# A change to a kernel

A Trainium2 kernel in raw Bass. Each change is traced through the code before it is run; then its result is given, and at the end why.

## The inputs

From the reference program:

~~~python
kernel_name = 'mk_adj_resnorm_d4_adj_r2_c8e243'
~~~

The reference program's inputs, by name, type and shape:

~~~text
x: float32 [4096, 64]
adj: float32 [4096, 4096]
L0_gnn_W: float32 [64, 64]
L0_gnn_b: float32 [64]
L1_gnn_W: float32 [64, 128]
L2_gnn_W: float32 [64, 64]
L2_gnn_Theta: float32 [64, 64]
L2_gnn_Wq: float32 [64, 64]
L2_gnn_bq: float32 [64]
L2_gnn_Wv: float32 [64, 64]
L2_gnn_bv: float32 [64]
L3_gnn_weight: float32 [64, 64]
L3_gnn_bias: float32 [64]
~~~

## The kernel

This version passes the check below. Parts that the changes do not touch are left out, as marked.

~~~python
import concourse.bass as bass
from concourse import mybir
from contextlib import ExitStack, contextmanager
import numpy as np
F32 = mybir.dt.float32
BF16 = mybir.dt.bfloat16
I32 = mybir.dt.int32
I16 = mybir.dt.int16
ALU = mybir.AluOpType
ACT = mybir.ActivationFunctionType
AX = mybir.AxisListType
P = 128
N = 4096
F = 64
NB = N // P
# ... lines 16 to 26 left out
ONE_EXPONENT_B = 2 ** 7
THETAS = [0.000244 + (1.0 - float(np.exp(-0.1 * it))) * (0.0003 - 0.000244) for it in range(2)]
class Step:
    def __init__(self, n, k, it, unroll, seq):
        self.n, self.k, self.it, self.unroll, self.seq = n, k, it, unroll, seq
        self.block = seq[n] if it is None else n + (seq[k] - k)
    def back(self, by):
        return Step(self.n - by, self.k - by, self.it, self.unroll, self.seq)
    def turn(self, slots, resident=0):
        before = len([m for m in range(resident, self.k) if (self.k - m) % slots == 0])
        return before if self.it is None else self.it * (self.unroll // slots) + before
def row_blocks(e, unroll, lead, body, seq=range(32)):
    groups = (NB - lead) // unroll
    assert lead + groups * unroll == NB
    assert len({seq[n] - n for n in range(lead, NB)}) == 1
    for n in range(lead):
        body(Step(n, n, None, unroll, seq))
    with e.Fori(0, groups) as it:
        for u in range(unroll):
            body(Step(it * unroll + (lead + u), lead + u, it, unroll, seq))
def last_step(n, seq=range(32)):
    return Step(n, n, None, 1, seq)
def wait(e, sem, value):
    if isinstance(value, int) and value <= 0:
        return
    e.wait_ge(sem, value)
def build(nc, d):
    ctx = ExitStack()
    with ctx:
        def sb(name, shape, dt=F32):
            return ctx.enter_context(nc.sbuf_tensor(name, shape, dt))
        ps = ctx.enter_context(nc.psum_tensor("ps", [P, 8, BANK], F32))
        res = sb("res", [P, NB, F])
        moved_block = sb("moved_block", [P, N])[:, :]
        moved = moved_block[:, 0:HALF].rearrange("p (n f) -> p n f", f=F)
        curT = moved_block[:, HALF:N]
        xw = sb("xw", [P, NB, F])
        spare = sb("spare", [P, 2, NB, F])
        cur = spare[:, 0, :, :]
        tmp = spare[:, 1, :, :]
        spare_block = spare[:, :, :, :].rearrange("p s n f -> p (s n f)")
        accT = sb("accT", [P, HALF])
        rows = sb("rows", [P, 2 * BANK])
        edgeT = sb("edgeT", [P, HALF])
        q2 = sb("query_twice", [P, N])
        x2 = sb("node_twice", [P, N])
        tally = edgeT[:, :].bitcast(BF16)
        stage = sb("stage", [P, 8, F])
        ident = sb("ident", [P, P])
        centre_w = sb("centre_w", [P, P])
        ident_b = sb("ident_b", [P, P], BF16)
        comp_b = sb("comp_b", [P, NB], BF16)
        ones = sb("ones", [P, 1])
        zeros_b = sb("zeros_b", [P, BANK], BF16)
        after_b = sb("after_b", [P, P], BF16)
        neg_ident_b = sb("neg_ident_b", [P, P], BF16)
        start_bias = sb("start_bias", [P, 1])
        less_one_exponent = sb("less_one_exponent", [P, 1])
        twice = sb("twice", [P, 7, P])
        w0, w1s, w1n, wq, wv, w2, w3 = (twice[:, i, :] for i in range(7))
        theta = sb("theta", [P, F])
        bv = sb("bv", [P, F])
        bq8 = sb("bq8", [P, 1])
        b0 = sb("b0", [P, 1])
        b3 = sb("b3", [P, 1])
        st = {n: sb(n, [P, NB]) for n in ("mean", "var", "std", "rdeg", "struct", "norm", "rnorm", "comp", "feat",
                                          "dv", "score", "node")}
        st["conn"], st["refuse"] = st["rdeg"], st["std"]
# ... lines 95 to 105 stand in the diff
        agg = [xw[:, 16 * s:16 * s + 16, :] for s in range(2)]
        stream = sb("stream", [P, 6, N])
        slot = [*(stream[:, s, :] for s in range(6)), q2[:, :], x2[:, :]]
        Hp = nc.dram_tensor("pruned", (NB, P, N), F32, kind="Internal").ap()
        starts_kept = nc.dram_tensor("row_starts", (P, N), BF16, kind="Internal").ap()
        def by_rows(m):
            return m.rearrange("(n p) c -> n p c", p=P)
        adj_b, adjT_b = by_rows(d["adj"]), by_rows(d["adjT"])
        @contextmanager
        def phase(name, ahead=()):
            made = list(ahead)
            def sem(n):
                s = nc.alloc_semaphore(f"{name}_{n}")
                made.append(s)
                return s
            with nc.Block() as block:
                yield block, sem
            nc.clear_and_free_semaphores(made)
            nc.all_engine_barrier()
        def loads_ahead(name):
            return [nc.alloc_semaphore(f"{name}_row_block_loaded{s}") for s in range(8)]
        nat4 = ps[:, 0:4, :].rearrange("p b (k f) -> p (b k) f", f=F)
        nat4b = ps[:, 4:8, :].rearrange("p b (k f) -> p (b k) f", f=F)
        fold4 = ps[:, 0:4, :].rearrange("p b c -> p (b c)")
        fold4b = ps[:, 4:8, :].rearrange("p b c -> p (b c)")
        def per_node(a):
            return a[:, :].unsqueeze(2).to_broadcast([P, NB, F])
        def per_node_part(a, k):
            return part(a, k).unsqueeze(2).to_broadcast([P, QB, F])
        def per_feature(a, blocks=NB):
            return a[:, :].unsqueeze(1).to_broadcast([P, blocks, F])
        def even_odd(a):
            return a.rearrange("p (c h q) -> p h c q", h=2, q=P)
# ... lines 139 to 161 left out
        def rows_to_columns(bank, before=lambda half: None):
# ... lines 163 to 272 left out
        def edge_products(sem, src, v_done, with_starts=False):
# ... lines 274 to 342 left out
            def make_starts(half):
                def make(act):
                    act.wait_ge(starts_counted, half + 1)
                    for c in range(4):
                        nc.scalar.activation(bank_of(tally, 4 * half + c).bitcast(I16), ps[:, c, :], ACT.Relu,
                                             bias=start_bias[:, :], scale=-float(ONE_EXPONENT_B))\
# ... lines 349 to 356 left out
        def edge_pass(block, sem, src, begun):
# ... lines 358 to 378 left out
            loaded = [*begun]
            places = (2, 3, 7, 6, 0, 1, 4, 5)
# ... lines 381 to 385 left out
            def _(sp):
                for n in range(8, NB):
                    sp.wait_ge(used, tenant(n)[-1] + 1)
                    sp.dma_start(slot[places[place(n)]], adj_b[n]).then_inc(loaded[place(n)], 16)
# ... lines 390 to 393 left out
            def _(pe):
# ... lines 395 to 397 left out
                for n in range(NB):
                    pe.wait_ge(loaded[place(n)], 16 * (len(tenant(n)) + 1))
                    if n % 8 == 0:
                        pe.wait_ge(v_taken, n // 8 + 1)
                    edge_block(n, slot[places[place(n)]]).then_inc(used, 1)
# ... lines 403 to 420 left out
        def two_halves(s):
            return slot[s].rearrange("p (n c) -> p n c", n=2)
# ... lines 423 to 446 left out
        SLOTS = 8
# ... lines 448 to 478 left out
        with phase("front") as (block, sem):
# ... lines 480 to 485 left out
            loaded = [sem(f"tile_loaded{s}") for s in range(SLOTS)]
# ... lines 487 to 517 left out
            def first_arrival(m):
                return loaded[m % SLOTS], 16 * (m // SLOTS + 1)
            def second_arrival(t):
                return loaded[t % SLOTS], 16 * (2 * TILES // SLOTS + t // SLOTS)
            def edge_arrival(n):
                return loaded[edge_place(n)], 16 * (4 * TILES // SLOTS - 1 + len(edge_tenant(n)) + 1)
            @block.sync
            def _(sp):
# ... lines 526 to 530 left out
                for m in range(2 * TILES):
# ... lines 532 to 534 left out
                    sp.dma_start(two_halves(m % SLOTS), pair_half(*first_tile(m))).then_inc(loaded[m % SLOTS], 16)
                for t in range(RESIDENT, 2 * TILES):
                    sp.wait_ge(used, 2 * TILES + t - SLOTS + 1)
                    sp.wait_ge(added, added_second[t - SLOTS])
                    sp.dma_start(two_halves(t % SLOTS), pair_half(*second_tile(t))).then_inc(loaded[t % SLOTS], 16)
                for n in range(NB):
# ... lines 541 to 545 left out
                    sp.dma_start(slot[edge_place(n)], adj_b[n]).then_inc(loaded[edge_place(n)], 16)
# ... lines 547 to 563 left out
            def _(pe):
# ... lines 565 to 573 left out
                def column_sums(src, half):
                    for e in range(2):
                        for c in range(4):
                            last = nc.tensor.matmul(ps[32 * c:32 * c + 1, 4 + half, :], ones[:, :],
# ... lines 578 to 657 left out
                for n in range(NB):
# ... lines 659 to 661 left out
                    edge_block(n, slot[edge_place(n)]).then_inc(used, 1)
# ... lines 663 to 697 left out
            def _(dve):
# ... lines 699 to 702 left out
                do(v.memset(ones[:, :], 1.0))
# ... lines 704 to 718 left out
                def count_tile(src, half, done, first):
                    counts = tally[:, HALF * half:HALF * half + HALF]
                    for e in range(2):
                        wait(dve, added, done - 2 + e)
# ... lines 723 to 755 left out
                for m in range(2 * TILES):
# ... lines 757 to 761 left out
                    else:
                        wait(dve, added, added_first[m] - 1)
                        if half in copied:
                            step = v.tensor_tensor(spare_block, slot[m % SLOTS], spare_block, ALU.add)
                        else:
# ... lines 767 to 769 left out
                            step = v.tensor_copy(spare_block, slot[m % SLOTS])
# ... lines 771 to 826 left out
        def global_softmax_scalar(act, sems):
            act.wait_ge(sems["bias_ready"], 1)
            nc.scalar.activation(st["score"][:, :], st["score"][:, :], ACT.Exp, bias=gl["gneg"][:, :],
                                 accum_out=gl["gsum"][:, :]).then_inc(sems["part_sum"], 1)
        starts = moved[:, :, :].rearrange("p n f -> p (n f)").bitcast(BF16)
        def half_blocks(m):
            half, k = divmod(m, HB)
            pair = adjT_b[NB - 2 - 2 * k:NB - 2 * k]
            return pair.rearrange("n p c -> p n c")[:, :, HALF * half:HALF * half + HALF]
        def two_half_blocks(s):
            return slot[(2, 3, 7, 0, 1, 4)[s]].rearrange("p (n c) -> p n c", n=2)
        SOFT = ("part_max", "all_max", "bias_ready", "part_sum", "all_sum")
        SL3 = 3
        CHUNK = 2 * BANK
        NC = N // CHUNK
        held = [*(stream[:, s, :] for s in range(3)), spare_block, moved_block]
        prod = [stream[:, 3 + s, :] for s in range(3)]
        def score_products(pe, t, scores_ready, chunk_used, stationary, operands):
            for c in range(NC):
                if t.n == 0:
                    pe.wait_ge(*operands[c])
                slot = (NC * t.k + c) % SL3
                wait(pe, chunk_used, t.n * NC + (c - 2))
                rows_n = slice(P * t.block, P * t.block + P)
                for h in range(2):
                    last = nc.tensor.matmul(ps[:, 2 * slot + h, :], stationary[F * h:F * h + F, rows_n],
                                            bank_of(edgeT[F * h:F * h + F, :], c), start=True, stop=True)
                last.then_inc(scores_ready, 1)
        def column_sums_begin():
            for half in range(2):
                nc.tensor.matmul(ps[:, 6 + half, :], zeros_b[:, 0:P], zeros_b[:, :],
                                 start=True, stop=False, skip_group_check=True)
        def take_all_rows(copy, half):
            return copy(rows[:, BANK * half:BANK * half + BANK], ps[:, 6 + half, :])
        def add_column_sums(w, src):
            for half in range(2):
                for g in range(4):
# ... lines 864 to 871 stand in the diff
                    between()
                dve.wait_ge(scores_ready, t.n * NC + (c + 1))
# ... lines 874 to 889 stand in the diff
                sem(n) for n in ("last_fold_ready", "last_fold_taken", "support_ready", "support_taken"))
            chain = sem("last_step")
            decay_ready, cleaned, weighed, summed, sup_split = (
                sem(n) for n in ("decay_ready", "decay_cleaned", "edges_weighed", "unit_summed", "support_split"))
            acc_taken, out_made, out_stored = sem("acc_taken"), sem("out_made"), sem("out_stored")
            out_norm = LayerNorm(lambda n: sem("out_" + n))
            SL, QC = 6, 4
            units = 2 * NB
            loaded, starts_loaded = next_ahead[0:SL], next_ahead[SL]
            clean = q2[:, 0:HALF]
            weight = [q2[:, HALF:N].bitcast(BF16)[:, HALF * i:HALF * i + HALF] for i in range(2)]
            support = [stream[:, 5, :].bitcast(BF16)[:, HALF * i:HALF * i + HALF].rearrange("p (n f) -> p n f", f=F)
                       for i in range(3)]
            @block.sync
            def _(sp):
                for m in range(SL, NB):
                    sp.wait_ge(weighed, 2 * QC * (m - SL + 1))
                    sp.dma_start(two_half_blocks(m % SL), half_blocks(m)).then_inc(loaded[m % SL], 16)
                for k in range(4):
                    sp.wait_ge(out_made, k + 1)
                    sp.dma_start(part(d["out"], k), part(cur, k)).then_inc(out_stored, 16)
                sp.wait_ge(out_stored, 64)
            @block.scalar
            def _(act):
                def clean_unit(u):
                    for c in range(QC):
                        act.wait_ge(decay_ready, QC * u + c + 1)
                        nc.scalar.activation(bank_of(clean, c).bitcast(I32), ps[:, c, :].bitcast(I32), ACT.Relu,
                                             bias=less_one_exponent[:, :], scale=1.0).then_inc(cleaned, 1)
                def take_fold(j):
                    act.wait_ge(fold_ready, j + 1)
                    nc.scalar.copy(bank_of(curT, TURN[j]), ps[:, 4 + j, :]).then_inc(fold_taken, 1)
                def take_support(j):
# ... lines 923 to 944 left out
            def _(dve):
# ... lines 946 to 954 left out
                for u in range(units):
                    m = u // 2
                    if u % 2 == 0:
                        dve.wait_ge(loaded[m % SL], 16 * (m // SL + 1))
                    wait(dve, summed, u - 1)
# ... lines 960 to 974 left out
                dve.wait_ge(summed, units)
# ... lines 976 to 982 left out
            def _(pe):
                def begin(half):
                    for c in range(QC):
                        wait(pe, cleaned, half * QC * (NB - 1) + half * (c + 1))
# ... lines 987 to 1028 left out
                for u in range(units):
# ... lines 1030 to 1041 left out
                    last.then_inc(summed, 1)
                pe.wait_ge(acc_taken, 4)
                project(nat4, accT, centre_w, out_norm.centred)
        for it in range(2):
            th = THETAS[it]
            last_it = it == 1
            with phase(f"i{it}_attend") as (block, sem):
                HELD = 5
                loaded = [sem(f"block_loaded{s}") for s in range(HELD)]
                scores_ready, chunk_used, max_ready = sem("scores_ready"), sem("chunk_used"), sem("max_ready")
                seen = sem("scores_seen")
                exp_done, rz_ready, summed = sem("exp_done"), sem("rz_ready"), sem("block_summed")
                edge_low, edge_high = sem("edge_low_taken"), sem("edge_high_taken")
                seq = [*((28, 29, 26, 27) if last_it else (26, 27, 28, 29)), 30, 31, *range(26)]
                R, LEAD = 3, 8
# ... lines 1057 to 1059 left out
                        nc.vector.tensor_copy(bank_of(edgeT, k), bank_of(fold4b, k)).then_inc(edge_low, 1)
                @block.scalar
                def _(act):
                    for k in (2, 3):
                        nc.scalar.copy(bank_of(edgeT, k), bank_of(fold4b, k)).then_inc(edge_high, 1)
                @block.sync
                def _(sp):
                    for n in range(R, NB):
                        wait(sp, chunk_used, (n - (HELD - 1)) * NC)
                        sp.dma_start(held[n % HELD], adj_b[seq[n]]).then_inc(loaded[n % HELD], 16)
                @block.tensor
                def _(pe):
                    def column_sum(t):
                        s = t.k % SL3
                        pe.wait_ge(rz_ready, t.n + 1)
                        add_column_sums(rz[:, s:s + 1], prod[s]).then_inc(summed, 1)
                    def body(t):
                        score_products(pe, t, scores_ready, chunk_used, q2,
                                       ((edge_low, 1), (edge_low, 2), (edge_high, 1), (edge_high, 2)))
                        if t.n == 0:
                            column_sums_begin()
                        if t.n >= 2:
                            column_sum(t.back(2))
                    for n in range(NB):
                        body(last_step(n, seq))
                    column_sum(last_step(NB - 2, seq))
                    column_sum(last_step(NB - 1, seq))
                @block.vector
                def _(dve):
                    def reciprocal(t):
                        s = t.k % SL3
                        dve.wait_ge(exp_done, t.n + 1)
                        nc.vector.reciprocal(rz[:, s:s + 1], zsum[:, s:s + 1]).then_inc(rz_ready, 1)
                    def body(t):
# ... lines 1094 to 1107 stand in the diff
                comp_ready, mask_ready, masked = sem("comp_ready"), sem("mask_ready"), sem("nodes_masked")
                comp_sems = {n: sem("comp_" + n) for n in SOFT}
                @block.scalar
                def _(act):
                    take_all_rows(nc.scalar.copy, 1).then_inc(high_taken, 1)
                    global_softmax_scalar(act, comp_sems)
                @block.gpsimd
                def _(pool):
                    global_softmax_pool(pool, comp_sems)
                @block.tensor
                def _(pe):
                    rows_to_columns(0, lambda half: pe.wait_ge((rows_taken, high_taken)[half], 1))\
                        .then_inc(att_ready, 1)
                    pe.wait_ge(comp_ready, 1)
                    for c in range(HB):
                        for h in range(2):
                            b = 2 * c + h
                            last = nc.tensor.matmul(fold4b[F * h:F * h + F, P * c:P * c + P],
                                                    comp_b[:, b:b + 1].to_broadcast([P, F]), ident_b[:, :],
                                                    start=True, stop=True)
                        if c % 4 == 3:
                            last.then_inc(mask_ready, 1)
                @block.vector
                def _(dve):
                    v = nc.vector
                    do = Chain(dve, chain)
                    take_all_rows(v.tensor_copy, 0).then_inc(rows_taken, 1)
                    do(v.tensor_scalar(st["score"][:, :], st["struct"][:, :], 0.5, None, ALU.mult))
                    dve.wait_ge(att_ready, 1)
                    do(v.tensor_scalar(st["mean"][:, :], columns(0), 0.5 / N, None, ALU.mult))
                    do(v.tensor_tensor(st["score"][:, :], st["mean"][:, :], st["score"][:, :], ALU.add))
                    global_softmax_vector(dve, do, comp_sems)
                    do(v.tensor_scalar(st["comp"][:, :], st["score"][:, :], th, None, ALU.is_ge))
                    v.tensor_copy(comp_b[:, :], st["comp"][:, :]).then_inc(comp_ready, 1)
                    do(v.tensor_scalar(st["refuse"][:, :], st["comp"][:, :], -REFUSE, REFUSE, ALU.mult, ALU.add))
                    do(v.tensor_tensor(st["feat"][:, :], st["norm"][:, :], st["comp"][:, :], ALU.mult))
                    do(v.tensor_scalar(st["feat"][:, :], st["feat"][:, :], FEAT_FLOOR, None, ALU.max))
                    for k in range(4):
# ... lines 1146 to 1160 stand in the diff
                moved_ready, deg_floor, deg_root = sem("moved_ready"), sem("deg_floor"), sem("deg_root")
                node_chain = sem("node_step")
                node_sems = {n: sem("node_" + n) for n in SOFT}
                chunk_loaded = [sem(f"chunk_loaded{s}") for s in range(3)]
                gathered, turned, aggT_taken, agg_turned, agg_scaled, scattered = (
                    sem(n) for n in ("gathered", "turned", "gathered_taken", "aggregate_turned",
                                     "aggregate_scaled", "scattered"))
                msg_taken, out_ready, out_taken = sem("msg_taken"), sem("out_ready"), sem("out_taken")
                next_ahead = [sem(f"last_layer_loaded{s}") for s in range(7)] if last_it else loads_ahead(f"i{it + 1}_edge")
                norm = LayerNorm(sem) if last_it else None
                chunk_slot = [spare_block, slot[6], slot[7]]
                groups, CH = 8, 4
                by_place = accT[:, :].rearrange("p (m q r) -> p q m r", q=4, r=32)
                turned_pair = [stream[:, 2 * y:2 * y + 2, :].rearrange("p s n -> p (s n)") for y in range(3)]
                def first_row(c):
                    return (24 + 8 * c) % NB
# ... lines 1177 to 1183 stand in the diff
                        g, c = divmod(x, CH)
                        rows_c = slice(first_row(c), first_row(c) + 8)
                        sp.dma_start(chunk_slot[x % 3].rearrange("p (n j) -> p n j", n=8),
# ... lines 1187 to 1202 stand in the diff
                            load_chunk(0)
                        if n == 29:
                            wait_stored(19)
                            load_chunk(1)
                    wait_stored(27)
                    sp.wait_ge(scores_ready, NB * NC)
                    load_chunk(2)
                    wait_stored(NB)
                    for x in range(3, groups * CH):
                        sp.wait_ge(gathered, x - 2)
                        sp.wait_ge(turned, x - 2)
                        load_chunk(x)
                    if last_it:
                        sp.wait_ge(gathered, groups * CH)
                        sp.dma_start(starts, starts_kept).then_inc(next_ahead[6], 16)
                    if last_it:
                        sp.wait_ge(scattered, groups - 1)
                        for m in range(3):
                            if m == 2:
                                sp.wait_ge(turned, groups * CH - 2)
                            sp.dma_start(two_half_blocks(m), half_blocks(m)).then_inc(next_ahead[m], 16)
                        sp.wait_ge(scattered, groups)
                        for m in range(3, 6):
                            sp.dma_start(two_half_blocks(m), half_blocks(m)).then_inc(next_ahead[m], 16)
                    else:
                        sp.wait_ge(scattered, groups - 1)
                        for n, s in ((0, 2), (1, 3)):
                            sp.dma_start(slot[s], adj_b[n]).then_inc(next_ahead[n], 16)
                        for n, s, x in ((2, 7, groups * CH - 3), (3, 6, groups * CH - 1)):
                            assert chunk_slot[x % 3] is slot[s]
                            sp.wait_ge(gathered, x + 1)
                            sp.wait_ge(turned, x + 1)
                            sp.dma_start(slot[s], adj_b[n]).then_inc(next_ahead[n], 16)
                        sp.wait_ge(scattered, groups)
                        for n, s in ((4, 0), (5, 1), (6, 4), (7, 5)):
                            sp.dma_start(slot[s], adj_b[n]).then_inc(next_ahead[n], 16)
                @block.tensor
# ... lines 1240 to 1246 stand in the diff
                        if t.n == 0:
                            column_sums_begin()
                        if t.n >= 2:
                            column_sum(t.back(2))
                    for n in range(NB):
                        body(last_step(n, seq))
                    column_sum(last_step(NB - 2, seq))
                    column_sum(last_step(NB - 1, seq))
                    pe.wait_ge(chunk_used, NB * NC)
                    rows_to_columns(5, lambda half: pe.wait_ge(rows_ready, half + 1)).then_inc(deg_ready, 1)
                    def gather(x):
                        g, c = divmod(x, CH)
                        if g == 0:
                            pe.wait_ge(moved_ready, c + 1)
                        src = chunk_slot[x % 3].rearrange("p (n j) -> p n j", n=8)
                        pe.wait_ge(chunk_loaded[x % 3], 16 * (x // 3 + 1))
                        if c == 0:
                            wait(pe, aggT_taken, g - 1)
                        if x == CH:
                            pe.wait_ge(copies_taken, 1)
                        for k in range(8):
                            h = k % 2
                            last = nc.tensor.matmul(ps[F * h:F * h + F, 4 + g % 2, :],
                                                    natural_block(moved, first_row(c) + k), src[:, k, :],
                                                    start=c == 0 and k < 2, stop=c == CH - 1 and k >= 6,
                                                    skip_group_check=True)
                        last.then_inc(gathered, 1)
                    def aggregate(g):
                        pe.wait_ge(aggT_taken, g + 1)
                        wait(pe, agg_scaled, 16 * g)
                        for b in range(16):
                            for q in range(4):
                                last = nc.tensor.matmul(
# ... lines 1280 to 1286 left out
                            if b % 4 == 0:
                                pe.wait_ge(agg_scaled, 16 * g + b + 4)
                            for h in range(2):
                                src = turned_pair[(2 * g + h) % 3].rearrange("p (n b r) -> p n b r", n=16, r=32)
                                for q in range(4):
                                    r = slice(32 * q, 32 * q + 32)
                                    last = nc.tensor.matmul(ps[F * h:F * h + F, q, :], agg[g % 2][r, b, :],
                                                            src[r, :, b, :], start=g == 0 and b == 0,
                                                            stop=g == groups - 1 and b == 15, skip_group_check=True)
                        last.then_inc(scattered, 1)
                    for g in range(groups):
                        for c in range(CH):
                            gather(CH * g + c)
                            if c == 0 and g > 0:
                                scatter(g - 1)
                        if g == 0:
                            pe.wait_ge(inverse_ready, 1)
                            for q in range(4):
                                for o in range(4):
                                    last = nc.tensor.matmul(
                                        ps[32 * o:32 * o + 32, 5, P + NB * q:P + NB * q + NB],
                                        ident[:, 32 * q:32 * q + 32], st["var"][:, :], start=True, stop=True)
                            last.then_inc(copies_ready, 1)
                        aggregate(g)
                    scatter(groups - 1)
                    pe.wait_ge(msg_taken, 4)
                    for pair in ((24, 16), (0, 8)) if last_it else ((0, 8), (24, 16)):
                        for k in range(8):
                            for n in pair:
                                h, m = divmod(place(n + k), 16)
                                at = 8 * TURN.index(n // 8) + k if last_it else n + k
                                last = nc.tensor.matmul(nat4b[:, at, :], accT[F * h:F * h + F, P * m:P * m + P],
                                                        theta[F * h:F * h + F, :], start=True, stop=True)
# ... lines 1320 to 1353 stand in the diff
                    act.wait_ge(deg_floor, 1)
                    nc.scalar.activation(st["dv"][:, :], st["dv"][:, :], ACT.Sqrt).then_inc(deg_root, 1)
                    act.wait_ge(summed, NB)
                    for half in range(2):
                        take_all_rows(nc.scalar.copy, half).then_inc(rows_ready, 1)
                    for g in range(groups):
                        act.wait_ge(gathered, CH * g + CH)
                        nc.scalar.copy(aggT[g % 2], ps[:, 4 + g % 2, :]).then_inc(aggT_taken, 1)
                        if g == 0:
                            act.wait_ge(copies_ready, 1)
                            nc.scalar.copy(inverse[:, :, :], ps[:, 5, P:2 * P].rearrange("p (q a) -> p a q", q=4))\
                                .then_inc(copies_taken, 1)
                            act.wait_ge(copies_taken, 1)
                        wait(act, scattered, g - 1)
                        for b in range(16):
                            if b % 8 == 0:
                                act.wait_ge(agg_turned, 2 * g + b // 8 + 1)
                            nc.scalar.activation(agg[g % 2][:, b, :], ps[:, 6 + b // 8, F * (b % 8):F * (b % 8) + F],
                                                 ACT.Copy, scale=inverse[:, slot_of_column_block(4 * g + b // 4), b % 4:b % 4 + 1])\
                                .then_inc(agg_scaled, 1)
                    act.wait_ge(scattered, groups)
                    for q in (0, 1):
                        nc.scalar.copy(by_place[:, q], ps[:, q, :].rearrange("p (m r) -> p m r", r=32))                            .then_inc(msg_taken, 1)
                @block.gpsimd
                def _(pool):
                    global_softmax_pool(pool, node_sems)
                @block.vector
                def _(dve):
                    v = nc.vector
                    do = Chain(dve, node_chain)
# ... lines 1384 to 1389 stand in the diff
                            .then_inc(turned, 1)
                    v.tensor_scalar(st["dv"][:, :], st["conn"][:, :], DEG_EPS, None, ALU.max).then_inc(deg_floor, 1)
                    do(v.tensor_tensor(st["score"][:, :], st["conn"][:, :], st["feat"][:, :], ALU.mult))
                    v.reduce_max(gl["gmax"][:, :], st["score"][:, :], AX.X).then_inc(node_sems["part_max"], 1)
                    dve.wait_ge(node_sems["all_max"], 1)
                    v.tensor_scalar(gl["gneg"][:, :], gl["gmaxall"][:, :], -1.0, None, ALU.mult)\
                        .then_inc(node_sems["bias_ready"], 1)
                    dve.wait_ge(deg_root, 1)
                    do(v.reciprocal(st["dv"][:, :], st["dv"][:, :]))
                    dve.wait_ge(node_sems["all_sum"], 1)
                    do(v.reciprocal(gl["grec"][:, :], gl["gsumall"][:, :]))
                    do(v.tensor_scalar(st["score"][:, :], st["score"][:, :], gl["grec"][:, :], None, ALU.mult))
                    do(v.scalar_tensor_tensor(out=st["node"][:, :], in0=st["score"][:, :], scalar=th,
                                              in1=st["comp"][:, :], op0=ALU.is_ge, op1=ALU.mult))
                    do(v.scalar_tensor_tensor(out=st["node"][:, :], in0=st["conn"][:, :], scalar=0.0,
                                              in1=st["node"][:, :], op0=ALU.is_gt, op1=ALU.mult))
                    do(v.tensor_tensor(st["node"][:, :], st["node"][:, :], st["dv"][:, :], ALU.mult))
                    for c in range(CH):
                        k = first_row(c) // QB
                        v.tensor_tensor(part(moved, k), part(xw, k), per_node_part(st["node"], k), ALU.mult)\
                            .then_inc(moved_ready, 1)
                    dve.wait_ge(deg_ready, 1)
                    do(v.tensor_scalar(st["var"][:, :], columns(5), DEG_EPS, None, ALU.max))
                    v.reciprocal(st["var"][:, :], st["var"][:, :]).then_inc(inverse_ready, 1)
                    for x in range(groups * CH):
                        turn(x)
                    dve.wait_ge(scattered, groups)
                    for q in (2, 3):
                        v.tensor_copy(by_place[:, q], ps[:, q, :].rearrange("p (m r) -> p m r", r=32))                            .then_inc(msg_taken, 1)
                    def message(i, k):
                        dve.wait_ge(out_ready, i // 2 + 1)
                        return v.scalar_tensor_tensor(out=part(cur, k), in0=part(nat4b, i if last_it else k), scalar=0.0,
                                                      in1=per_node_part(st["dv"], k), op0=ALU.max, op1=ALU.mult)
# ... lines 1423 to 1462 left out
~~~

## The check

Each version is built for the chip and then run in the instruction-level simulator with its race detector on. The run must end, and the outputs must be finite and agree with the reference within bounds. A version can fail by a data race, a semaphore race, a deadlock, NaN or inf, wrong values, a read of memory that it has not written, or a refusal by the build. The simulator fills memory that was never written with NaN and refuses most reads of bytes that still belong to an earlier tile. The race detector takes semaphore waits and drains, with what follows from them, as order. Queue order serves between TensorE's matmuls and transposes, except in the row-tile case below; on another engine it does not order a compute instruction's write after an earlier compute instruction's read, whatever the distance. It also counts as data races, when nothing orders them, two engines on one PSUM bank and 32-partition quadrant, reads included; two matmuls from different row tiles of one tiling mode into one bank and quadrant; and two Pool instructions in which different Q7 cores both read or both write the same 16 partitions, the cores being counted from each operand's start partition. A wait on an engine's compute instruction covers its earlier compute instructions. Most reads of SBUF or PSUM bytes last written under another tensor's name are refused, padding included.

## Change 1, to the kernel above

~~~diff
--- before.py
+++ after.py
@@ -95,11 +95,11 @@
         per_partition = sb("per_partition", [P, 6])
         gl = {n: per_partition[:, i:i + 1]
               for i, n in enumerate(("gmax", "gmaxall", "gneg", "gsum", "gsumall", "grec"))}
-        mx4 = sb("mx4", [P, 3, 4])
-        negmax = sb("negmax", [P, 3])
-        zsum = sb("zsum", [P, 3])
-        rz = sb("rz", [P, 3])
-        cut = sb("cut", [P, 3])
+        mx4 = sb("mx4", [P, 4, 4])
+        negmax = sb("negmax", [P, 4])
+        zsum = sb("zsum", [P, 4])
+        rz = sb("rz", [P, 4])
+        cut = sb("cut", [P, 4])
         both_w = sb("both_w", [P, P])
         inverse = sb("inverse", [P, NB, 4])
         aggT = [curT[:, BANK * s:BANK * s + BANK] for s in range(2)]
@@ -864,8 +864,7 @@
                     last = nc.tensor.matmul(ps[32 * g:32 * g + 1, 6 + half, :], w, bank_of(src, 4 * half + g),
                                             start=False, stop=False, skip_group_check=True)
             return last
-        def weighted_scores(dve, t, block_in, seen, scores_ready, chunk_used, max_ready, between=None):
-            s = t.k % SL3
+        def weighted_scores(dve, t, block_in, out, s, seen, scores_ready, chunk_used, max_ready, between=None):
             for c in range(NC):
                 slot = (NC * t.k + c) % SL3
                 if between and c == NC - 1:
@@ -874,16 +873,15 @@
                 dve.sem_inc(seen, 1)
                 cols = slice(CHUNK * c, CHUNK * c + CHUNK)
                 nc.vector.tensor_tensor_reduce(
-                    out=prod[s][:, cols], in0=ps[:, 2 * slot:2 * slot + 2, :].rearrange("p a b -> p (a b)"),
+                    out=out[:, cols], in0=ps[:, 2 * slot:2 * slot + 2, :].rearrange("p a b -> p (a b)"),
                     in1=block_in[:, cols], scale=1.0, scalar=NEG_HUGE, op0=ALU.mult, op1=ALU.max,
                     accum_out=mx4[:, s, c:c + 1]).then_inc(chunk_used, 1)
             dve.wait_ge(chunk_used, t.n * NC + NC)
             nc.vector.tensor_reduce(negmax[:, s:s + 1], mx4[:, s, :], AX.X, ALU.max, negate=True)\
                 .then_inc(max_ready, 1)
-        def exponentials(act, t, max_ready, exp_done):
-            s = t.k % SL3
+        def exponentials(act, t, out, s, max_ready, exp_done):
             act.wait_ge(max_ready, t.n + 1)
-            nc.scalar.activation(prod[s], prod[s], ACT.Exp, bias=negmax[:, s:s + 1],
+            nc.scalar.activation(out, out, ACT.Exp, bias=negmax[:, s:s + 1],
                                  accum_out=zsum[:, s:s + 1]).then_inc(exp_done, 1)
         def last_layer(block, sem, next_ahead, norm, msg_taken):
             fold_ready, fold_taken, sup_ready, sup_taken = (
@@ -1094,14 +1092,17 @@
                         if t.k >= R:
                             dve.wait_ge(loaded[t.k % HELD], 16 * (t.turn(HELD, R) + 1))
                         wait(dve, summed, t.n - 2)
-                        weighted_scores(dve, t, held[t.k % HELD], seen, scores_ready, chunk_used, max_ready,
+                        weighted_scores(dve, t, held[t.k % HELD], prod[t.k % SL3], t.k % SL3, seen, scores_ready,
+                                        chunk_used, max_ready,
                                         (lambda: reciprocal(t.back(1))) if t.k >= 1 else None)
                     for n in range(NB):
                         body(last_step(n, seq))
                     reciprocal(last_step(NB - 1, seq))
                 @block.scalar
                 def _(act):
-                    row_blocks(act, 3, LEAD, lambda t: exponentials(act, t, max_ready, exp_done), seq)
+                    def body(t):
+                        exponentials(act, t, prod[t.k % SL3], t.k % SL3, max_ready, exp_done)
+                    row_blocks(act, 3, LEAD, body, seq)
             with phase(f"i{it}_prune") as (block, sem):
                 rows_taken, att_ready, chain = sem("rows_taken"), sem("att_ready"), sem("dve_step")
                 high_taken = sem("high_rows_taken")
@@ -1146,15 +1147,25 @@
                         dve.wait_ge(mask_ready, k + 1)
                         v.tensor_tensor(bank_of(edgeT, k), bank_of(fold4b, k), bank_of(accT, k), ALU.mult)\
                             .then_inc(masked, 1)
-                HELD = 6
                 places = [held[0], held[1], held[4], held[2], held[3], q2[:, :]]
-                loaded = [sem(f"block_loaded{s}") for s in range(HELD)]
-                stored = [sem(f"block_stored{s}") for s in range(SL3)]
+                loaded = [sem(f"block_loaded{s}") for s in range(6)]
+                product = [*prod, held[2]]
+                stored = [sem(f"block_stored{s}") for s in range(4)]
                 scores_ready, chunk_used, max_ready = sem("scores_ready"), sem("chunk_used"), sem("max_ready")
                 seen = sem("scores_seen")
                 exp_done, cut_ready, pruned = sem("exp_done"), sem("cut_ready"), sem("pruned")
                 seq = [24, 25, 23, 21, 22, *range(26, NB), *range(21)]
-                R, LEAD = 5, 11
+                R = 5
+                def place_of(m):
+                    return m % 6 if m < 9 else (4, 5, 0, 1, 2)[(m - 9) % 5]
+                def loads_before(m):
+                    return len([k for k in range(R, m) if place_of(k) == place_of(m)])
+                def product_of(n):
+                    return n % 3 if n < 5 else (3, 2, 0, 1)[(n - 5) % 4]
+                def stores_before(n, s):
+                    return len([k for k in range(n) if product_of(k) == s])
+                def load_behind(m):
+                    return m - 6 if m < 9 else m - 5 + (m >= 20)
                 summed, rows_ready, deg_ready, inverse_ready, copies_ready, copies_taken = (
                     sem(n) for n in ("block_summed", "edge_sums_taken", "edge_sums_ready", "edge_inverse_ready",
                                      "inverse_copied", "inverse_taken"))
@@ -1177,7 +1188,7 @@
                 def place(n):
                     return (n + 8) % NB
                 def buffer(t):
-                    return places[t.k % HELD]
+                    return places[place_of(t.n)]
                 @block.sync
                 def _(sp):
                     def load_chunk(x):
@@ -1187,16 +1198,16 @@
                                      Hp[rows_c].rearrange("n p j -> p n j")[:, :, BANK * g:BANK * g + BANK])\
                             .then_inc(chunk_loaded[x % 3], 16)
                     def wait_stored(blocks):
-                        for s in range(SL3):
-                            sp.wait_ge(stored[s], 16 * len(range(s, blocks, SL3)))
+                        for s in range(4):
+                            sp.wait_ge(stored[s], 16 * stores_before(blocks, s))
                     def load(n):
-                        sp.dma_start(places[n % HELD], adj_b[seq[n]]).then_inc(loaded[n % HELD], 16)
+                        sp.dma_start(places[place_of(n)], adj_b[seq[n]]).then_inc(loaded[place_of(n)], 16)
                     load(R)
                     for n in range(NB):
                         sp.wait_ge(pruned, n + 1)
-                        sp.dma_start(Hp[seq[n]], prod[n % SL3]).then_inc(stored[n % SL3], 16)
+                        sp.dma_start(Hp[seq[n]], product[product_of(n)]).then_inc(stored[product_of(n)], 16)
                         for m in range(R + 1, NB):
-                            if n == m - HELD + (m >= 14) + (m >= 22):
+                            if n == load_behind(m):
                                 load(m)
                         if n == 28:
                             wait_stored(11)
@@ -1240,7 +1251,7 @@
                 def _(pe):
                     def column_sum(t):
                         pe.wait_ge(pruned, t.n + 1)
-                        add_column_sums(ones[:, :], prod[t.k % SL3]).then_inc(summed, 1)
+                        add_column_sums(ones[:, :], product[product_of(t.n)]).then_inc(summed, 1)
                     def body(t):
                         score_products(pe, t, scores_ready, chunk_used, x2,
                                        [(masked, c + 1) for c in range(NC)])
@@ -1320,34 +1331,43 @@
                         last.then_inc(out_ready, 1)
                 @block.vector
                 def _(dve):
-                    def prune(t):
-                        s = t.k % SL3
+                    def threshold(t):
+                        s = t.n % 4
                         dve.wait_ge(exp_done, t.n + 1)
                         nc.vector.scalar_tensor_tensor(
                             out=cut[:, s:s + 1], in0=zsum[:, s:s + 1], scalar=th,
                             in1=st["refuse"][:, bass.ds(t.block, 1)], op0=ALU.mult, op1=ALU.add)\
                             .then_inc(cut_ready, 1)
+                    def prune(t):
+                        s, kept = t.n % 4, product[product_of(t.n)]
                         dve.wait_ge(cut_ready, t.n + 1)
                         nc.vector.scalar_tensor_tensor(
-                            out=prod[s], in0=prod[s], scalar=cut[:, s:s + 1], in1=buffer(t),
+                            out=kept, in0=kept, scalar=cut[:, s:s + 1], in1=buffer(t),
                             op0=ALU.is_ge, op1=ALU.mult,
                             accum_out=st["conn"][:, bass.ds(t.block, 1)]).then_inc(pruned, 1)
                     def body(t):
-                        s = t.k % SL3
-                        if t.k >= R:
-                            dve.wait_ge(loaded[t.k % HELD], 16 * (t.turn(HELD, R) + 1))
-                        wait(dve, stored[s], t.turn(SL3) * 16)
-                        wait(dve, summed, t.n - 2)
-                        weighted_scores(dve, t, buffer(t), seen, scores_ready, chunk_used, max_ready)
-                        if t.k >= 1:
+                        s = product_of(t.n)
+                        if t.n >= R:
+                            dve.wait_ge(loaded[place_of(t.n)], 16 * (loads_before(t.n) + 1))
+                        if t.n == 5:
+                            dve.wait_ge(pruned, 4)
+                        wait(dve, stored[s], stores_before(t.n, s) * 16)
+                        tenants = [k for k in range(t.n) if product_of(k) == s]
+                        if tenants:
+                            dve.wait_ge(summed, tenants[-1] + 1)
+                        weighted_scores(dve, t, buffer(t), product[s], t.n % 4, seen, scores_ready, chunk_used,
+                                        max_ready, (lambda: threshold(t.back(1))) if t.n >= 1 else None)
+                        if t.n >= 1:
                             prune(t.back(1))
                     for n in range(NB):
                         body(last_step(n, seq))
+                    threshold(last_step(NB - 1, seq))
                     prune(last_step(NB - 1, seq))
                     dve.wait_ge(pruned, NB)
                 @block.scalar
                 def _(act):
-                    row_blocks(act, 3, LEAD, lambda t: exponentials(act, t, max_ready, exp_done), seq)
+                    for n in range(NB):
+                        exponentials(act, last_step(n, seq), product[product_of(n)], n % 4, max_ready, exp_done)
                 @block.scalar
                 def _(act):
                     global_softmax_scalar(act, node_sems)
@@ -1384,6 +1404,8 @@
                     def turn(x):
                         dve.wait_ge(chunk_loaded[x % 3], 16 * (x // 3 + 1))
                         y = x // 2
+                        if x == 2:
+                            dve.wait_ge(stored[3], 16 * stores_before(NB, 3))
                         if y >= 3:
                             dve.wait_ge(scattered, (y - 3) // 2 + 1)
                         v.transpose(turned_pair[y % 3][:, N * (x % 2):N * (x % 2) + N], chunk_slot[x % 3])\
~~~

### Trace

1. Hunks, in order.
 - Hunk 1: `mx4`, `negmax`, `zsum`, `rz`, `cut` grow from 3 to 4 columns.
 - Hunks 2 and 3: `weighted_scores` and `exponentials` take `out` and `s` as arguments.
 - Hunk 4: the attend phase passes `prod[t.k % SL3], t.k % SL3`.
 - Hunk 5, prune phase: `product = [*prod, held[2]]`, four `stored` semaphores, and the new functions `place_of`, `loads_before`, `product_of`, `stores_before`, `load_behind`. `HELD` and `LEAD` go.
 - Hunks 6 and 7: `buffer(t)`, the loads, stores and `wait_stored` use these functions.
 - Hunk 8: the PE's `column_sum` reads `product[product_of(t.n)]`.
 - Hunk 9: `prune` is split into `threshold` and `prune`, there are new waits in the DVE body, and the ACT loop is fully unrolled.
 - Hunk 10: `turn(2)` waits for `stored[3]`.

2. Small tiles: each partition grows by 16 + 4 + 4 + 4 + 4 = 32 bytes. The total cannot be formed from the printed lines, and the growth is small. In attend, `s` is still `t.k % 3` and `out` is still `prod[s]`, so that phase keeps its addresses and waits.

3. Do the resident blocks sit where `places` says? Attend's last five turns, n = 27..31, hold blocks 21..25 in `held[2], held[3], held[4], held[0], held[1]`. Prune's `seq` starts 24, 25, 23, 21, 22 with places `held[0], held[1], held[4], held[2], held[3]`. These agree.

4. Is `held[2]` free when it becomes `product[3]`? As place 3 it serves only m = 3, since from m = 9 the cycle is (4,5,0,1,2). `product_of(5)` = 3 is the first use as a product. Before it, `if t.n == 5: dve.wait_ge(pruned, 4)` covers the reads of block 3. Closed there.

5. Product reuse: `product_of` gives 0,1,2,0,1, then 3,2,0,1,3,2,... For n = 6, slot 2 has tenant 2, so the body waits for `stored[2] >= 16` and `summed >= 3`. For n = 9, slot 3 has tenant 5, so it waits for `stored[3] >= 16` and `summed >= 6`. Both readers, the DMA store and the PE sums, are covered. Each `stored[s]` has only one DMA in flight, since the next tenant waits for the full count.

6. Can those waits deadlock? For n = 3, `summed >= 1` needs the column sum of 0, which the PE issues in its turn 2 after `score_products(2)`. That sum needs `pruned >= 1`, from DVE turn 1. For n = 6, the sum of 2 is in PE turn 4. For n = 31, slot 1 ((31-5)%4 = 2 gives slot 0) is corrected: the slot is 0, the earlier tenant is 27, and its sum is in PE turn 29. Every dependency looks backwards, so there is no cycle.

7. `threshold(n-1)` runs before the fourth chunk of turn n and waits for `exp_done >= n`. ACT needs only `max_ready >= n`, incremented at the end of turn n-1. `prune` waits for `cut_ready >= n` before it reads `cut`. The four-column statistics at n+4 are reached after `chunk_used` self-waits and `exp_done` waits that cover the earlier reads. No hole here.

8. Row-block loads up to the end. Load 6 goes to place 0 behind n = 0 (tenant 0). Load 9 goes to place 4 behind n = 4 (tenant 4). Load 14 goes to place 4 behind n = 9 (tenant 9). Load 20 goes to place 5 behind n = 16 (tenant 15). Load 31 goes to place 0 behind n = 27 (tenant 26). `loads_before` counts the same places, for example m = 10 in place 5 waits for 32. Loads never meet the previous tenant's reads.

9. Who writes the same buffers besides `load`? `chunk_slot = [spare_block, slot[6], slot[7]]`, where `slot[6]` is q2. Place 4 is `held[3]`, which is `spare_block`; place 5 is q2. The sync loop keeps `if n == 28: wait_stored(11)` with `load_chunk(0)`, and `if n == 29: wait_stored(19)` with `load_chunk(1)`. Which blocks are the last tenants of places 4 and 5?

10. Before the change, `n % 6` put 4, 10, 16, 22, 28 in place 4 and 5, 11, 17, 23, 29 in place 5. `pruned >= 29` at n = 28 and `pruned >= 30` at n = 29 therefore ended their use. Now `(4, 5, 0, 1, 2)[(m - 9) % 5]` gives place 4 for m = 9, 14, 19, 24, 29 and place 5 for m = 10, 15, 20, 25, 30. `load(29)` is issued at n = 25 and puts its block in `spare_block`; `load(30)` at n = 26 puts its block in q2.

11. At n = 28 the sync queue has `pruned >= 29`, meaning block 28 is done. `wait_stored(11)` waits for stores of blocks 0 to 10 only. `load_chunk(0)` has no other wait before its `dma_start` into `spare_block`. On DVE, `prune(28)` ends turn 29; `prune(29)` comes at the end of turn 30 and reads `in1=buffer(t)` = `spare_block`. Nothing orders that read before the chunk's write.

12. Could any wait chain close it? `pruned` for block 29 is waited for by the sync queue only at n = 29, after `load_chunk(0)` is issued. `wait_stored(19)` also concerns earlier stores. The same occurs one turn later: `load_chunk(1)` writes q2 after `pruned >= 30`, while `prune(30)` still has to read block 30 from q2. No wait that the sync queue passes before it issues these two loads covers these reads.

13. Hunk 10: `turned_pair[1]` covers stream 2 and 3, and x = 2 is its first write. The `stored[3]` wait guards `product[3]`'s last store; sums are covered through `deg_ready`. That place holds.

14. Weighing: the unordered write into `spare_block` against `prune(29)` exists in every schedule, already in iteration 0, and q2 repeats it with block 30. Altered values would follow from it, but the detector should meet the unordered pair first. The forecast is a data race between the chunk-load DMA and the VectorE read.

Verdict before the run: it fails with a data race (chance of passing: 4 in 100).

### Result

The version failed with a data race.

~~~text
RaceCondition: Single-core race (core 0)
READ(spare) without proper synchronization with prior op WRITE(spare) that updates i0_prune_chunk_loaded0 to 16, but this READ only waited on i0_prune_chunk_loaded0 >= 0 since its last clear or decrement (2 increments before that are not counted). The prior op is SDMA packets on HWDGE queue of SP (qSPDynamicHW) engines 0,1,2,3,4,5,6,7,8,9,10,11,12,13,14,15 (#177 on engine 0).
Prior Instruction I-3530 :  SP DMACopy wait:S[i0_prune_block_stored3]>=32 out=[dt.float32@spare_set:[[4096, 128], [512, 8], [1, 512]]] in=[dt.float32@pruned_set+12582912:[[4096, 128], [524288, 8], [1, 512]]] queue=qSPDynamicHW mode=Copy oob_is_err=True cce_op=AluOpType.bypass single_packet=False ant_dge_precooked=True  update:S[i0_prune_chunk_loaded0]+=16
Current Instruction I-6917 : DVE TensorScalarPtr wait:S[i0_prune_cut_ready]>=30 out=[dt.float32@stream_set+8192:[[24576, 128], [1, 4096]], dt.float32@rdeg_set+18:[[32, 128], [1, 1]]] in=[dt.float32@stream_set+8192:[[24576, 128], [1, 4096]], dt.float32@cut_set+1:[[4, 128], [1, 1]], dt.float32@spare_set:[[4096, 128], [1, 4096]]] op0=AluOpType.is_ge reverse0=False op1=AluOpType.mult reverse1=False apply_transpose=False is_tensor_scalar_addr=False is_scalar_tensor_tensor=True is_tensor_tensor_scan=False negate_second_output=False  update:S[i0_prune_pruned]++1
~~~

## Trying a fix

Step 11 found it. I-3530, behind `wait_stored(11)` (last wait stored3 >= 32), is `load_chunk(0)` into `spare`. I-6917 is `prune(29)`: cut column 29 % 4 = 1, `conn` column seq[29] = 18, cut_ready >= 30. Step 12 names the twin, `load_chunk(1)` on q2.

~~~diff
--- before.py
+++ after.py
@@ -1210,8 +1210,8 @@
                             if n == load_behind(m):
                                 load(m)
-                        if n == 28:
+                        if n == 29:
                             wait_stored(11)
                             load_chunk(0)
-                        if n == 29:
+                        if n == 30:
                             wait_stored(19)
                             load_chunk(1)
~~~

At n = 29 the sync queue already holds `pruned >= 30`, which covers block 29's last read of `spare_block`; at n = 30 it holds `pruned >= 31`, which covers block 30 in q2. The store waits still cover the chunks' rows, and no load uses places 4 or 5 afterwards. No turn before the end of the loop waits for a chunk, so no cycle arises. What remains is a fault in the four-way product rotation that the first race hid; recounting its waits shows none. Chance of passing: 91 in 100.

The patched version passed the check.

The run confirms that moving the two chunk loads to n = 29 and n = 30 clears the reported race; its q2 half was not tested alone, and the patched version was not run on a chip. It cures the fault: the waits `pruned` >= 30 and >= 31 now precede the writes. Each chunk load is issued one trip later. Explicit `pruned` waits before the two loads would also serve.

## Why change 1 failed

A DMA may overwrite a buffer that a compute engine reads only once the order that the check takes, here a wait before the DMA's issue, covers the last read of the buffer's last tenant. The rule comes from the check, which takes semaphore waits as order. Formerly `n % HELD` made 28 and 29 the last tenants of places 4 and 5, and the trip's own `pruned` wait covered them. On a chip, the architecture page of the Trainium skill calls unsynced concurrent access to the same memory a real hazard; the adjacency block that `prune` still has to read could be overwritten by chunk data (not run).

The trace in hindsight. The forecast was right. Steps 10 and 11 decided it: they follow block 29 into `spare_block` and find no wait that covers its prune. The source offset in the message agrees: 12582912 / 524288 = 24 is `first_row(0)`.

The second fault, in step 12, follows from the code, but the message does not name it. The patched version lacks it, since `load_chunk(1)` now comes after `pruned` >= 31. The passing run also found no fault in the four-product rotation, whose lines the patch leaves as they are.

To carry over. When a change re-maps which block sits in which buffer, recompute the last tenant of every buffer that a later DMA reuses, and check that the wait before that reuse, here fixed by a trip number, still covers that tenant's last read.
